# Three-layer graph attention network with edge features and log-softmax output

A Trainium2 kernel in Tile, and a series of changes to it. Each change is traced through the code, then its result is given.

The kernel handles edges in chunks of 512 and batches of four chunks; in layer 0 a Python generator, `sorter`, reorders most batches by one-hot matmuls into `px` and `pm` and stores the sorted features, stamps and keys in DRAM. In each layer the main loop scores a unit of chunks, transposes its probabilities, sums the weighted rows into `p_g` and stores partial results in `tables`, while `Picker` rebuilds picked source rows from `halves` with one-hot `hot` tiles. TensorE does the transposes and products into eight PSUM banks (two each for "a" and "x", one each for "m", "s", "p" and "g"), and ScalarE and VectorE copy them out. Generators and explicit calls fix the order in which the code writes instructions, and Tile derives the semaphores and gives each tile its slot at its first write.

## The inputs

The reference program's inputs, by name, type and shape:

~~~text
x: float32 [6250, 64]
src: int32 [206250]
dst: int32 [206250]
edge_attr_64: float32 [206250, 64]
L0_gnn_Wq: float32 [3, 64, 64]
L0_gnn_bq: float32 [3, 64]
L0_gnn_Wk: float32 [3, 64, 64]
L0_gnn_bk: float32 [3, 64]
L0_gnn_Wv: float32 [3, 64, 64]
L0_gnn_bv: float32 [3, 64]
L0_gnn_We: float32 [3, 64, 64]
L0_gnn_Ws: float32 [3, 64, 64]
L0_gnn_bs: float32 [3, 64]
L0_gnn_ln_gamma: float32 [2, 64]
L0_gnn_ln_beta: float32 [2, 64]
~~~

## The kernel

This version passes the check below. Parts that the changes do not touch are left out, as marked.

~~~python
from contextlib import ExitStack
import concourse.bass as bass
import concourse.tile as tile
from concourse import mybir
from concourse.bass import ds
from concourse.masks import make_identity
from concourse._compat import with_exitstack
F32 = mybir.dt.float32
I32 = mybir.dt.int32
BF16 = mybir.dt.bfloat16
FP16 = mybir.dt.float16
F32R = mybir.dt.float32r
AF = mybir.ActivationFunctionType
ALU = mybir.AluOpType
AX = mybir.AxisListType
ENG = mybir.EngineType
P = 128
D = 64
L = 3
T = 4
CH = T * P
BIG = 1.0e30
M_INIT = -1.0e20
NONE = 1.0e6
EPS = 1e-5
W = 32
BITS = 5
FAR = 2.0**100
GS = 4
LB = 4
FB = 4
BW = 6
BINS = 2 * LB
QUARTERS = P // W
PAIR = 2 * LB
NP = BINS * BW
GC = 16
ROWS = 8
STRIDE = W // 2
BACK = 8
PICKED = (1, 2, 2)
LEAD = 4
def slot(j):
    return j % 2 * (LB // 2) + j // 2
# ... lines 45 to 64 left out
):
    nc = tc.nc
    N = out.shape[0]
    NB = x.shape[0] // P
    NC = dst.shape[0]
    GS = 4
    groups = [(g, min(GS, NB - g)) for g in range(0, NB, GS)]
    J = -(-NC * NB // P)
    const = ctx.enter_context(tc.tile_pool(name="const", bufs=1))
    dram = ctx.enter_context(tc.tile_pool(name="dram", bufs=1, space=bass.MemoryType.DRAM))
    state = ctx.enter_context(tc.tile_pool(name="state", bufs=1))
    psum = ctx.enter_context(tc.tile_pool(name="psum", bufs=2, space=bass.MemoryType.PSUM))
    def ps(tag):
        return psum.tile([P, 512], F32, tag=tag, name=f"ps_{tag}")
    ident = const.tile([P, P], F32, name="ident")
    make_identity(nc, ident)
    wcat = const.tile([D, L, 3 * D], F32, name="wcat")
    bcat = const.tile([P, L, 3 * D], F32, name="bcat")
# ... lines 83 to 86 left out
    wq = const.tile([D, L, D], F32, name="wq")
    nc.sync.dma_start(wq, Wq.rearrange("l i o -> i l o"))
    bqT = const.tile([D, L], F32, name="bqT")
    with nc.allow_non_contiguous_dma(reason="three columns"):
        nc.scalar.dma_start(bqT, bq.rearrange("l o -> o l"))
    we = const.tile([D, L, D], F32, name="we")
    nc.sync.dma_start(we, We.rearrange("l i o -> i l o"))
    ev = const.tile([P, L, D], F32, name="ev")
    nc.sync.dma_start(ev[D:P], We.rearrange("l i o -> i l o"))
    eq = const.tile([D, L, P], F32, name="eq")
# ... lines 97 to 102 left out
    gb = const.tile([P, L - 1, 2, D], F32, name="gb")
    nc.scalar.dma_start(gb[:, :, 0, :], gamma.partition_broadcast(P))
    nc.scalar.dma_start(gb[:, :, 1, :], beta.partition_broadcast(P))
    eps = const.tile([P, 1], F32, name="eps")
    nc.vector.memset(eps, EPS)
    src_sb = const.tile([P, NC * T], I32, name="src_sb")
    nc.scalar.dma_start(src_sb, src)
    y = state.tile([P, NB, D], F32, name="y")
    nc.sync.dma_start(y, x.rearrange("(b p) d -> p b d", p=P))
    sk = state.tile([P, NB, D], F32, name="sk")
    qq = state.tile([P, NB * P], F32, name="qq")
    acc = state.tile([P, NB * P], F32, name="acc")
    meta = state.tile([P, NB, 3], F32, name="meta")
    pairs = dram.tile([P * J, 2], I32, name="pairs")
    n_pairs = const.tile([1, 1], I32, name="n_pairs")
    with tc.tile_pool(name="plan", bufs=1) as plan:
        NK = -(-NC // P)
        rows = plan.tile([P, NK, CH], I32, name="rows")
        first = plan.tile([P, NK], F32, name="first")
        last = plan.tile([P, NK], F32, name="last")
# ... lines 123 to 130 left out
        base = plan.tile([P, NB], F32, name="base")
        nc.gpsimd.iota(base, pattern=[[P, NB]], base=0, channel_multiplier=0, allow_small_or_imprecise_dtypes=True)
        chunk = plan.tile([P, NK], F32, name="chunk")
        nc.gpsimd.iota(chunk, pattern=[[P, NK]], base=0, channel_multiplier=1, allow_small_or_imprecise_dtypes=True)
        c_lo = plan.tile([P, NK], F32, name="c_lo")
        nc.vector.tensor_scalar(c_lo, chunk, -NONE, None, ALU.add)
        c_hi = plan.tile([P, NK], F32, name="c_hi")
        nc.vector.tensor_scalar(c_hi, chunk, 1.0, None, ALU.add)
        p_lo, p_hi = ps("a"), ps("s")
        for k in range(NK):
            has = plan.tile([P, NB], F32, tag="has", bufs=2, name="has")
            nc.vector.tensor_scalar(has, base, first[:, k : k + 1], None, ALU.is_gt)
            nc.vector.scalar_tensor_tensor(has, base, last[:, k : k + 1], has, ALU.is_le, ALU.mult)
            for col, p in ((c_lo, p_lo), (c_hi, p_hi)):
                m = plan.tile([P, NB], F32, tag="m", bufs=4, name="m")
                nc.vector.tensor_scalar(m, has, col[:, k : k + 1], None, ALU.mult)
                nc.tensor.transpose(p[:NB, k * P : (k + 1) * P], m, ident)
        span = plan.tile([NB, 3], F32, name="span")
# ... lines 149 to 153 left out
        ones = plan.tile([NB, P], F32, name="ones")
        nc.vector.memset(ones, 1.0)
        spread = plan.tile([NB, 2, P], F32, name="spread")
        nc.vector.tensor_scalar(spread[:, 0, :], ones, span[:, 0:1], None, ALU.mult)
        nc.vector.tensor_scalar(spread[:, 1, :], ones, span[:, 2:3], None, ALU.mult)
        upto = plan.tile([NB, NB], F32, name="upto")
# ... lines 160 to 166 left out
        end = plan.tile([P, NB], F32, name="end")
        nc.vector.tensor_copy(end, p_end[:, :NB])
        shift = plan.tile([P, NB], F32, name="shift")
        nc.vector.tensor_copy(shift, p_first[:, :NB])
        step = plan.tile([P, NB], F32, name="step")
# ... lines 172 to 174 left out
        pair = plan.tile([P, J], F32, name="pair")
        nc.gpsimd.iota(pair, pattern=[[1, J]], base=0, channel_multiplier=J, allow_small_or_imprecise_dtypes=True)
        of_b = plan.tile([P, J], F32, name="of_b")
        nc.vector.memset(of_b, 0.0)
        of_c = plan.tile([P, J], F32, name="of_c")
        nc.vector.tensor_scalar(of_c, pair, shift[:, 0:1], None, ALU.add)
        for b in range(NB - 1):
            past = plan.tile([P, J], F32, tag="past", bufs=2, name="past")
# ... lines 183 to 185 left out
        both = plan.tile([P, J, 2], I32, name="both")
# ... lines 187 to 199 left out
    def norm(pool, t, i):
        stat = pool.tile([P, NB], F32, tag="stat", name="stat", bufs=2)
        sq = pool.tile([P, NB, D], F32, tag="sq", name="sq", bufs=1)
# ... lines 203 to 206 left out
        var = pool.tile([P, NB], F32, tag="stat", name="var", bufs=2)
# ... lines 208 to 214 left out
    for layer in range(L):
        table = dram.tile([NB * P, 2 * D], F32, name=f"table{layer}")
        with tc.tile_pool(name=f"node{layer}", bufs=2) as work:
            for g, n in groups:
# ... lines 219 to 221 left out
                xT = work.tile([D, GS * P], F32, name="xT")
# ... lines 223 to 225 left out
                qT = work.tile([D, GS * P], F32, name="qT")
# ... lines 227 to 230 left out
                kv = work.tile([P, GS, 2 * D], F32, name="kv")
# ... lines 232 to 249 left out
        with tc.tile_pool(name=f"ahead{layer}", bufs=1) as ahead, tc.tile_pool(name=f"edge{layer}", bufs=2) as work:
            def load(pipe, iv):
                c = nc.values_load(
                    pairs[ds(iv, 1), 1:2],
                    engines=(ENG.SP, ENG.Pool),
                    min_val=0,
                    max_val=NC - 1,
                    skip_runtime_bounds_check_because="pairs of a block run from its first chunk to its last",
                )
                feat = pipe.intermediate_tile([P, T, 3 * D], F32, name="feat")
                to = pipe.intermediate_tile([P, CH], I32, name="to")
                idx = pipe.intermediate_tile([P, T], I32, name="idx")
                nc.gpsimd.tensor_copy(idx, src_sb[:, ds(c * T, T)])
                for t in range(T):
                    nc.gpsimd.indirect_dma_start(
                        out=feat[:, t, : 2 * D],
                        out_offset=None,
                        in_=table[:, :],
                        in_offset=bass.IndirectOffsetOnAxis(ap=idx[:, t : t + 1], axis=0),
                    )
                nc.sync.dma_start(to, dst[ds(c, 1), :].to_broadcast([P, CH]))
                nc.sync.dma_start(feat[:, :, 2 * D :], ea[ds(c, 1)].rearrange("o (t p) d -> p (o t) d", p=P))
                return feat, to, idx
            def attend(pipe, iv, loaded):
# ... lines 274 to 281 left out
                cur = work.tile([P, 3], F32, name="cur", bufs=3)
                nc.vector.tensor_copy(cur, meta[:, ds(b, 1), :])
                q = work.tile([P, P], F32, name="q", bufs=3)
# ... lines 285 to 288 left out
                featT = work.tile([P, CH], F32, name="featT")
# ... lines 290 to 292 left out
                score = work.tile([P, CH], F32, name="score")
                nc.vector.tensor_scalar(score, to, cur[:, 0:1], -BIG, ALU.not_equal, ALU.mult)
                new = work.tile([P, 2], F32, name="new", bufs=3)
# ... lines 296 to 305 left out
                neg = work.tile([P, 1], F32, name="neg", bufs=3)
                nc.vector.tensor_scalar(neg, new[:, 0:1], -1.0, None, ALU.mult)
                keep = work.tile([P, 1], F32, name="keep", bufs=3)
                nc.scalar.activation(keep, cur[:, 1:2], AF.Exp, bias=neg)
                total_p = work.tile([P, 1], F32, name="total_p", bufs=3)
                prob = work.tile([P, CH], F32, name="prob")
# ... lines 312 to 315 left out
                probT = work.tile([P, CH], F32, name="probT")
# ... lines 317 to 329 left out
        with tc.tile_pool(name=f"post{layer}", bufs=2) as work:
            inv = work.tile([P, NB], F32, name="inv", bufs=1)
            nc.vector.tensor_scalar(inv, meta[:, :, 2], 1.0e-30, None, ALU.max)
            nc.vector.reciprocal(inv, inv)
            for g, n in groups:
                w = work.tile([P, GS, P], F32, name="w")
# ... lines 336 to 344 left out
                wT = work.tile([P, GS * P], F32, name="wT")
# ... lines 346 to 360 left out
    with tc.tile_pool(name="end", bufs=1) as work:
        x0 = work.tile([P, NB, D], F32, name="x0")
        nc.sync.dma_start(x0, x.rearrange("(b p) d -> p b d", p=P))
        top = work.tile([P, NB], F32, name="top")
        nc.vector.tensor_reduce(top, y, AX.X, ALU.max)
        nc.vector.tensor_tensor(y, y, top.unsqueeze(2).to_broadcast([P, NB, D]), ALU.subtract)
        ex = work.tile([P, NB, D], F32, name="ex")
        nc.scalar.activation(ex, y, AF.Exp)
        lse = work.tile([P, NB], F32, name="lse")
# ... lines 370 to 399 left out
):
    nc = tc.nc
    N = out.shape[0]
    NB = x.shape[0] // P
    NC = dst.shape[0]
    NK = -(-NC // P)
    R = P + 2
# ... lines 407 to 420 left out
    const = ctx.enter_context(tc.tile_pool(name="const", bufs=1))
    dram = ctx.enter_context(tc.tile_pool(name="dram", bufs=1, space=bass.MemoryType.DRAM))
    state = ctx.enter_context(tc.tile_pool(name="state", bufs=1))
    psum = ctx.enter_context(tc.tile_pool(name="psum", bufs=2, space=bass.MemoryType.PSUM))
    inputs = ctx.enter_context(tc.tile_pool(name="inputs", bufs=1))
    picks = ctx.enter_context(tc.tile_pool(name="picks", bufs=3))
    feats = ctx.enter_context(tc.tile_pool(name="feats", bufs=FB))
    turns = ctx.enter_context(tc.tile_pool(name="turns", bufs=1))
    ahead = ctx.enter_context(tc.tile_pool(name="ahead", bufs=3))
    work = ctx.enter_context(tc.tile_pool(name="work", bufs=2))
    small = ctx.enter_context(tc.tile_pool(name="small", bufs=3))
    gates = ctx.enter_context(tc.tile_pool(name="gates", bufs=4 * LB))
    nodes = ctx.enter_context(tc.tile_pool(name="nodes", bufs=2))
    first_layer = ctx.enter_context(ExitStack())
    sorts = first_layer.enter_context(tc.tile_pool(name="sorts", bufs=2))
    def ps(tag):
        return psum.tile([P, 512], F32, tag=tag, name=f"ps_{tag}", bufs={"a": 2, "x": 2}.get(tag, 1))
    NT = NC // LB
    U0 = LEAD
    assert NP < NB and NT % 2 == 0 and U0 % 2 == 0
    EARLY = PICKED[0] * QUARTERS * BW
    rows_now = inputs.tile([P, NB, D], F32, name="rows_now")
    halves = {0: inputs.tile([P, EARLY, 2, D], F32R, name="halves")}
    start = turns.tile([P, NK * CH], F32, name="start")
    def placed(layer, k):
        return k < NT and (layer > 0 or k >= U0)
    def picked(layer, k):
        return PICKED[layer] if placed(layer, k) else 0
    eaS = dram.tile([NC, D, CH], F32, name="eaS")
    eaP = dram.tile([NT, P, LB * T * D], F32, name="eaP")
    toS = dram.tile([NT, P, CH], BF16, name="toS")
    keyS = dram.tile([NT // 2, 2 * QUARTERS, 2, LB, W], FP16, name="keyS")
    xts = [x] + [dram.tile([NB * P, D], F32, name=f"x{i}") for i in range(1, L)]
    HEAD = U0 * LB * T
    src_a = const.tile([P, HEAD], I32, name="src_a")
    nc.sync.dma_start(src_a, src[:, :HEAD])
    src_b = const.tile([P, NC * T], I32, name="src_b")
    loaded = {}
    def fetch(layer, k):
        c0, m = batches[k]
        feat = feats.tile([P, LB * T * 2 * D], F32, name="feat")
# ... lines 462 to 482 left out
    def indices(layer, k, c):
        c0, _ = batches[k]
        if not layer and k < U0:
            return src_a, (c0 + c) * T
        return src_b, (c0 + c) * T
    def gather_all(layer, k):
        for c in range(batches[k][1]):
            gather(layer, k, c, *indices(layer, k, c))
    pending = []
    def await_turn(layer, k):
        pending.extend((layer, k, c) for c in range(batches[k][1]))
    def release(layer, upto, copy=nc.vector.tensor_copy):
        while pending and pending[0][0] == layer and pending[0][1] * LB + pending[0][2] < upto:
            layer, k, c = pending.pop(0)
            index, i = indices(layer, k, c)
            gate = gates.tile([P, T], I32, name="gate")
            copy(gate, index[:, i : i + T])
            gather(layer, k, c, gate, 0)
    ident = const.tile([P, P], F32, name="ident")
    make_identity(nc, ident)
    count = const.tile([P, 1], F32, name="count")
    nc.gpsimd.iota(count, pattern=[[0, 1]], base=0, channel_multiplier=1, allow_small_or_imprecise_dtypes=True)
    spot = const.tile([P, T], F32, name="spot")
    nc.gpsimd.iota(spot, pattern=[[P, T]], base=2 * P + 1, channel_multiplier=1, allow_small_or_imprecise_dtypes=True)
    ruler = const.tile([P, CH], FP16, name="ruler")
    nc.gpsimd.iota(ruler, pattern=[[1, CH]], base=0, channel_multiplier=0, allow_small_or_imprecise_dtypes=True)
    rank = const.tile([P, BW], F32, name="rank")
    nc.gpsimd.iota(rank, pattern=[[P, BW]], base=0, channel_multiplier=1, allow_small_or_imprecise_dtypes=True)
    edges = const.tile([P, BINS + 1], F32, name="edges")
# ... lines 512 to 526 left out
    bqT = const.tile([D, L], F32, name="bqT")
    bkT = const.tile([D, L], F32, name="bkT")
# ... lines 529 to 531 left out
    ws = const.tile([D, L, D + 1], F32, name="ws")
    nc.scalar.dma_start(ws[:, :, :D], Ws.rearrange("l i o -> i l o"))
    sb = const.tile([P, L, D + 1], F32, name="sb")
    nc.scalar.dma_start(sb[:, :, :D], bs.partition_broadcast(P))
    def enter(g, n):
        y = rows_now[:, g : g + n]
        nc.sync.dma_start(y, x[g * P : (g + n) * P, :].rearrange("(j p) d -> p j d", p=P))
        return y
    def rows_of(g, n):
        y = nodes.tile([P, GS, D], F32, name="xr")[:, :n]
        nc.sync.dma_start(y, x[g * P : (g + n) * P, :].rearrange("(j p) d -> p j d", p=P))
        return y
# ... lines 544 to 548 left out
    spans = dram.tile([NK * P, 2], F32, name="spans")
    places = dram.tile([NC, BITS + 1, CH], BF16, name="places")
    base = const.tile([1, len(batches)], I32, name="base")
    spare_row = nodes.tile([P, 2, GS, R], F32, name="both", bufs=1).rearrange("p h j c -> p (h j c)")
    assert 5 * NC <= 4 * GS * R and NC <= GS * P
    ends = spare_row[0:1, : 2 * NC].rearrange("o (c two) -> o c two", two=2)
    span = const.tile([P, NK, 2], F32, name="span")
    low = const.tile([P, NK + 1], F32, name="low")
    tables = [dram.tile([(NB + 1) * P + BACK, R], F32, name=f"part{h}") for h in range(2)]
    empty = const.tile([P, R], F32, name="empty")
    qq = dram.tile([P, (NB + 1) * P + BACK], F32, name="qq")
    sk = state.tile([P, NB, D + 1], F32, name="sk")
    eps = const.tile([P, 1], F32, name="eps")
    def locate(k, m):
        half = CH // 2
        for i in range(2):
            at = slice(k * CH + i * half, k * CH + (i + 1) * half)
            room = nodes.tile([P, 2, GS, P], F32, name="w", bufs=1).rearrange("p h j c -> p (h j c)")
# ... lines 567 to 577 left out
    own = const.tile([P, 1], F32, name="own")
    nc.vector.tensor_copy(own, count)
    bit = const.tile([P, BITS + 1], F32, name="bit")
# ... lines 581 to 587 left out
    code = const.tile([P, LB * (BITS + 1)], F32, name="code")
# ... lines 589 to 596 left out
    codeT = const.tile([P, P], BF16, name="codeT")
    nc.vector.memset(codeT, 0.0)
    nc.vector.tensor_scalar(codeT[: LB * (BITS + 1)], pc[: LB * (BITS + 1), :P], FAR, None, ALU.mult)
    tos = [const.tile([P, CH], BF16, name=f"to{i}") for i in range(2)]
# ... lines 601 to 617 left out
    fours = sorts.tile([P, 2 * T * D], F32, name="eN", bufs=1)
# ... lines 619 to 627 left out
    def mask_out(k):
        n = min(P, NC - k * P)
        nc.vector.tensor_scalar(
            start[:n, k * CH : (k + 1) * CH], rows[k][:n], float(N), low[:n, k : k + 1], ALU.min, ALU.subtract
        )
    eq = const.tile([D, L, P], F32, name="eq")
    be = const.tile([P, L], F32, name="be")
    def widen(i):
# ... lines 636 to 638 left out
        room = sorts.tile([P, 2 * T * D], F32, name="eN", bufs=1)
# ... lines 640 to 657 left out
    def judge():
# ... lines 659 to 661 left out
        odd = nodes.tile([P, GS * P], F32, name="wT", bufs=1)[0:1].bitcast(BF16)[:, : 2 * NC]
# ... lines 663 to 693 left out
    ve = const.tile([P, L, D], F32, name="ve")
    bvb = const.tile([P, L, D], F32, name="bvb")
    gb = const.tile([P, L - 1, 2, D], F32, name="gb")
    ROW_ONE, ROW_P, ROW_H, ROW_B = BITS, BITS + 1, BITS + 2, BITS + 3
    assert NT * LB <= NC and U0 >= 1
    NG = -(-NT * LB // GC)
    few = const.tile([P, NG], F32, name="few")
    fewest = const.tile([1, NG], F32, name="fewest")
    worst = const.tile([1, 1], F32, name="worst")
    tri = const.tile([P, P], BF16, name="tri")
    ones = const.tile([P, P], BF16, name="ones")
    keyc = const.tile([P, LB], BF16, name="keyc")
    pickc = const.tile([P, LB], BF16, name="pickc")
    twice = const.tile([P, D], F32R, name="twice")
    kept = {0: const.tile([P, PAIR, QUARTERS, W], F32R, name="kept0")}
    stamps = [const.tile([P, LB * T, W], BF16, name=f"stamp{i}") for i in range(2)]
# ... lines 710 to 720 left out
    def mark(g):
# ... lines 722 to 724 left out
        S = src_b[:, c0 * T : (c0 + m) * T]
        misc = sorts.tile([P, ROWS, GC * T], BF16, name="misc")[:, :, : m * T]
        pos = sorts.tile([P, GC * T], F32, name="pos")[:, : m * T]
        spare = sorts.tile([P, 5, GC * T], F32, name="spare", bufs=1)[:, :, : m * T]
        ge = sorts.tile([P, BINS + 1, GC * T], FP16, name="ge", bufs=1)[:, :, : m * T]
# ... lines 730 to 748 left out
        counts = sorts.tile([P, BINS * GC * T], FP16, name="counts", bufs=1)[:, : BINS * n]
# ... lines 750 to 803 left out
    class Move:
# ... lines 805 to 809 left out
        def load(self, i):
            self.raw[i] = sorts.tile([P, 2 * T * D], F32, name="raw", bufs=4)
            nc.sync.dma_start(
                self.raw[i].rearrange("p (c d) -> p c d", d=D),
                ea[self.c0 + 2 * i : self.c0 + 2 * i + 2].rearrange("c (t p) d -> p (c t) d", p=P),
            )
        def part(self, i, n):
            words = self.rest[i] if n else self.raw[i]
            return words.bitcast(BF16).rearrange("p (e two) -> p e two", two=2)[:, :, 0 if n == 2 else 1]
        def prepare(self, t, i):
            if t == 1:
                self.rest[i] = sorts.tile([P, 2 * T * D], F32, name="rest", bufs=4)
                nc.vector.tensor_tensor(self.rest[i], self.raw[i], self.part(i, 0), ALU.subtract)
                if not i:
                    misc, self.pos = marks[self.c0 // GC]
                    self.at = (self.c0 % GC) * T
                    spots = slice(self.at, self.at + LB * T)
                    nc.vector.tensor_copy(self.stamp[:, :, :BITS], misc[:, :BITS, spots].rearrange("p r c -> p c r"))
                    nc.vector.tensor_copy(
                        self.stamp[:, :, ROW_P : ROW_B + 1], misc[:, BITS:, spots].rearrange("p r c -> p c r")
                    )
            elif t == 2:
                nc.vector.tensor_tensor(self.part(i, 2), self.rest[i], self.part(i, 1), ALU.subtract)
        def row(self, t, i):
            for c in range(2 * i, 2 * i + 2):
                hit = sorts.tile([P, CH], BF16, name="hit", bufs=16)
                at = self.at + c * T + t
                nc.vector.tensor_scalar(hit, ruler, self.pos[:, at : at + 1], None, ALU.is_equal)
                self.hits[t, c] = hit
        def products(self, ts):
            if not ts[0]:
                self.px = [ps("x") for _ in range(2)]
                self.pm = ps("m")
            for t in ts:
                for i in range(2):
                    for part in range(3):
                        for j in range(2):
                            nc.tensor.matmul(
                                self.px[i][j * D : (j + 1) * D, :],
                                self.part(i, part)[:, (j * T + t) * D : (j * T + t + 1) * D],
                                self.hits[t, 2 * i + j],
                                start=(t == 0 and part == 0),
                                stop=(t == T - 1 and part == 2),
                            )
            for t in ts:
                for c in range(LB):
                    nc.tensor.matmul(
                        self.pm[c * W : (c + 1) * W, :],
                        self.stamp[:, c * T + t, :],
                        self.hits[t, c],
                        start=(t == 0),
                        stop=(t == T - 1),
                    )
        def drain(self):
            self.to = sorts.tile([P, CH], BF16, name="to", bufs=1)
            nc.scalar.copy(self.to, self.pm)
            for i in range(2):
                self.eT[i] = sorts.tile([P, CH], F32, name="eT")
                nc.scalar.copy(self.eT[i], self.px[i])
            nc.scalar.dma_start(toS[self.k], self.to)
            for i in range(2):
                c = self.c0 + 2 * i
                nc.scalar.dma_start(eaS[c : c + 2].rearrange("c d e -> (c d) e"), self.eT[i])
        def across(self, i):
            pn = ps("ma"[i])
            for t in range(T):
                nc.tensor.transpose(pn[:, t * P : (t + 1) * P], self.eT[i][:, t * P : (t + 1) * P], ident)
            eN = sorts.tile([P, 2 * T * D], F32, name="eN", bufs=1)
            nc.scalar.copy(
                eN.rearrange("p (j t d) -> p t j d", j=2, d=D), pn.rearrange("p (t j d) -> p t j d", j=2, d=D)
            )
            nc.scalar.dma_start(eaP[self.k, :, 2 * i * T * D : 2 * (i + 1) * T * D], eN)
        def index(self):
            k = self.k
            pa = ps("a")
            pi = pa[:, : T * LB].rearrange("p (t c) -> p t c", t=T)
            pk = pa[:LB, 2 * P :]
            nc.tensor.matmul(pk, keyc, self.to[:, : 2 * P], start=True, stop=True)
            for t in range(T):
                nc.tensor.matmul(pi[:, t], self.to[:, t * P : (t + 1) * P], pickc, start=True, stop=True)
            nc.vector.tensor_scalar(
                src_b[:, k * LB * T : (k + 1) * LB * T].rearrange("p (c t) -> p t c", t=T),
                pi,
                float(N - 1),
                None,
                ALU.min,
            )
            key = small.tile([LB, 2 * QUARTERS, W], FP16, name="key", bufs=1)
            nc.scalar.copy(key.rearrange("c q e -> c (q e)"), pk)
            nc.scalar.dma_start(keyS[k // 2, :, k % 2].rearrange("q c e -> c q e"), key)
            coded.add(k)
    def sorter():
        ks = list(range(U0, NT)) + list(range(U0))
        moves = [Move(k, n) for n, k in enumerate(ks)]
        marked = []
        for move in moves:
            g = move.c0 // GC
            if not marked or marked[-1][0] != g:
                marked.append((g, move))
        halves = [(t, i) for t in range(T) for i in range(2)]
        for i in range(2):
# ... lines 911 to 920 left out
        yield
        marking = iter(())
        prior = None
        for n, move in enumerate(moves):
            after = moves[n + 1] if n + 1 < len(moves) else None
            if not n or moves[n - 1].c0 // GC != move.c0 // GC:
                for _ in marking:
                    pass
                marking = mark(marked.pop(0)[0]) if marked else iter(())
                at = 0
            if prior:
                prior.index()
                prior.across(0)
            if at == 8:
                next(marking, None)
            at += 1
            yield
            for half in halves[4:]:
                move.row(*half)
            move.products((0, 1))
            next(marking, None)
            at += 1
            yield
# ... lines 944 to 946 left out
            if after:
                for half in halves[:4]:
                    after.prepare(*half)
            next(marking, None)
            at += 1
            yield
# ... lines 953 to 955 left out
            move.products((2, 3))
            if after:
                for t, i in halves[4:6]:
                    after.prepare(t, i)
                    if n + 2 < len(moves):
                        moves[n + 2].load(i)
            move.drain()
            next(marking, None)
            at += 1
            yield
            prior = move
        prior.index()
        for i in range(2):
# ... lines 969 to 972 left out
        last = small.tile([1, 1], F32, name="least")
# ... lines 974 to 994 left out
    def halve(layer, most):
        for g, n in groups:
            if most and halved.get(g, 0) < layer < L and (layer - 1, g) in written:
                split(layer, g, n)
                most -= 1
    class Picker:
        def __init__(self, layer):
            self.layer = layer
            ts = range(PICKED[layer])
            self.loads = [(k, t) for k in range(U0 if not layer else 0, NT, 2) for t in ts]
            self.aims = [(k, t, i) for k, t in self.loads for i in range(QUARTERS // 2)]
            self.banks = list(self.aims)
            self.keys, self.hots = {}, {}
            self.turn = 0
        def load(self):
            while self.loads and len(self.keys) < 2:
                k, t = self.loads[0]
                if not self.layer and not {k, k + 1} <= coded:
                    return
                key = picks.tile([P, PAIR * P], FP16, name="key", bufs=2)
                nc.sync.dma_start(
                    key,
                    keyS[k // 2, t * QUARTERS : (t + 1) * QUARTERS].rearrange("q k c e -> (q k c e)").partition_broadcast(P),
                )
                self.keys[k, t] = key
                self.loads.pop(0)
        def aim(self):
            self.load()
            if not self.aims or self.aims[0][:2] not in self.keys or self.hots:
                return
            k, t, i = self.aims.pop(0)
            made = []
            for h in range(BW):
                hot = picks.tile([P, 2 * PAIR * W], F32R, name="hot", bufs=BW)
                nc.vector.tensor_scalar(
                    hot,
                    self.keys[k, t][:, 2 * i * PAIR * W : 2 * (i + 1) * PAIR * W],
                    rank[:, h : h + 1],
                    None,
                    ALU.is_equal,
                )
                made.append(hot)
            self.hots[k, t, i] = made
            if i == QUARTERS // 2 - 1:
                del self.keys[k, t]
            self.load()
        def bank(self, tag="x"):
            if not self.banks:
                return
            self.aim()
            k, t, i = self.banks.pop(0)
            made = self.hots.pop((k, t, i))
            px = ps(tag)
            for q in range(2):
                for h in range(BW):
                    b = (t * QUARTERS + 2 * i + q) * BW + h
                    assert halved[b] == self.layer
                    cols = slice(q * PAIR * W, (q + 1) * PAIR * W)
                    nc.tensor.matmul(
                        px[:, cols],
                        halves[b >= EARLY][:, b - EARLY * (b >= EARLY)].rearrange("p h d -> p (h d)"),
                        made[h][:, cols],
                        start=(h == 0),
                        stop=(h == BW - 1),
                    )
            nc.scalar.copy(
                kept[t][:, :, 2 * i : 2 * i + 2].rearrange("p c q e -> p q c e"),
                px.rearrange("p (q c e) -> p q c e", q=2, e=W),
            )
            if self.layer:
                self.aim()
        def natural(self, k, t, c, out):
            those = kept[t][:, k % 2 * LB + c].rearrange("p q e -> p (q e)")
            nc.tensor.matmul(out, those, twice, start=True, stop=True)
        def naturals(self, k, tags):
            if not picked(self.layer, k):
                return
            n = PICKED[self.layer]
            if n == 1:
                pn = ps(tags[0]).rearrange("p (k c d) -> p k c d", k=2, d=D)
            for j in range(2):
                if n > 1:
                    pn = ps(tags[j]).rearrange("p (t c d) -> p t c d", t=n, d=D)
                for t in range(n):
                    for c in range(LB):
                        self.natural(k + j, t, c, pn[:, t if n > 1 else j, c])
                found = loaded[self.layer, k + j]
                if n > 1:
                    nc.vector.tensor_copy(found[:, :, :n, 0].rearrange("p c t d -> p t c d"), pn)
                else:
                    nc.vector.tensor_copy(found[:, :, 0, 0], pn[:, j])
    def late():
        for g, n in groups + [(NB, 1)]:
# ... lines 1088 to 1092 left out
            if g == 0:
# ... lines 1094 to 1097 left out
                nc.scalar.dma_start(gb[:, :, 1, :], beta.partition_broadcast(P))
            elif g // GS < L:
                widen(g // GS)
            yield
# ... lines 1102 to 1105 left out
    def project(layer, g, n, y):
# ... lines 1107 to 1109 left out
        xT = nodes.tile([D, GS * P], F32, name="xT", bufs=1)
# ... lines 1111 to 1114 left out
        qs = nodes.tile([P, GS * P], F32, name="qs", bufs=1)
# ... lines 1116 to 1130 left out
    def norm(t, n, i, more=False):
        stat = small.tile([P, GS, nc.vector.BN_STATS_DIM], F32, name="stat")
        mv = small.tile([P, GS, nc.vector.BN_AGGR_DIM], F32, name="mv")
# ... lines 1134 to 1137 left out
        dev = small.tile([P, GS], F32, name="dev")[:, :n]
# ... lines 1139 to 1150 left out
    def finish(layer, g, n):
        at_end = g + n == NB
        both = nodes.tile([P, 2, GS, R], F32, name="both", bufs=1)
# ... lines 1154 to 1163 left out
        mm = small.tile([P, 2, GS], F32, name="mm")[:, :, :n]
        qb = sk[:, g : g + n, D].unsqueeze(1).to_broadcast([P, 2, n])
        nc.vector.tensor_tensor(mm, qb, both[:, :, :n, P], ALU.subtract)
        top = small.tile([P, GS], F32, name="top")[:, :n]
# ... lines 1168 to 1173 left out
        w = nodes.tile([P, 2, GS, P], F32, name="w", bufs=1)
# ... lines 1175 to 1182 left out
        wT = nodes.tile([P, GS * P], F32, name="wT", bufs=1)
        nc.scalar.copy(wT[:, : n * P], pt[:, : n * P])
        el = small.tile([P, 2, GS], F32, name="el")[:, :, :n]
        nc.vector.tensor_tensor(el, mm, both[:, :, :n, P + 1], ALU.mult)
        inv = small.tile([P, GS], F32, name="inv")
        has = small.tile([P, GS], F32, name="has")[:, :n]
# ... lines 1189 to 1192 left out
        vb = nodes.tile([P, GS, D], F32, name="vb", bufs=1)[:, :n]
# ... lines 1194 to 1219 left out
        top = small.tile([P, GS], F32, name="high")[:, :n]
        nc.vector.tensor_reduce(top, y, AX.X, ALU.max)
        nc.vector.tensor_tensor(y, y, top.unsqueeze(2).to_broadcast([P, n, D]), ALU.subtract)
        ex = nodes.tile([P, GS, D], F32, name="ex", bufs=1)[:, :n]
# ... lines 1224 to 1228 left out
        lse = small.tile([P, GS], F32, name="lse")
# ... lines 1230 to 1245 left out
    def advance(those=None):
        those = active if those is None else those
        for g in list(those):
            if next(g, those) is those:
                those.remove(g)
    class Unit:
        def __init__(self, layer, c, m):
            self.layer, self.c, self.m = layer, c, m
            self.rows = P if m > 1 else W
            self.q = ahead.tile([P, (LB - 1) * STRIDE + W], F32, name="q")
# ... lines 1256 to 1265 left out
        def ask(self):
            k = self.c // LB
            b = nc.values_load(
                base[0:1, k : k + 1],
                engines=(ENG.SP,),
                min_val=0,
                max_val=NB * P,
                skip_runtime_bounds_check_because="the least of a batch's nodes, NB*128 at most",
            )
            self.b = b + STRIDE * (self.c % LB)
            n = (self.m - 1) * STRIDE + W
            nc.sync.dma_start(self.q[:, :n], qq[:, ds(self.b, n)])
        def feat(self, j):
            c = self.c + j
            return loaded[self.layer, c // LB][:, c % LB]
        def across(self):
            self.featT = work.tile([P, LB, CH], F32, name="featT")
            if not self.plain:
                self.turned(True)
# ... lines 1285 to 1291 left out
        def turn(self, i):
            js = range(2 * i, min(2 * i + 2, self.m))
            if self.plain:
                for j in js:
                    pt = ps("a")
                    for t in range(T):
                        nc.tensor.transpose(
                            pt[:, t * P : (t + 1) * P], self.feat(j)[:, t].rearrange("p h d -> p (h d)"), ident
                        )
                    nc.scalar.copy(self.featT[:, j, :], pt)
                return
            n = len(js)
            pt = ps("a")[:, : n * CH // 2].rearrange("p (j t e) -> p j t e", j=n, e=P)
            for j in js:
                rows = self.feat(j)[:, :, 0].rearrange("p t d -> p (t d)")
                for t in range(0, T, 2):
                    nc.tensor.transpose(pt[:, j - js[0], t // 2], rows[:, t * D : (t + 2) * D], ident)
            featT = self.featT[:D, js[0] : js[0] + n, :].rearrange("d j (t h e) -> d j t h e", h=2, e=P)
            for h in range(2):
                nc.scalar.copy(featT[:, :, :, h, :], pt[h * D : (h + 1) * D])
        def scores(self, bank):
            n = self.rows
            self.p_s = ps(bank)
            quarters = [slice(slot(j) * W, (slot(j) + 1) * W) for j in range(n // W)]
            for j, rows in enumerate(quarters):
                nc.tensor.matmul(self.p_s[rows], codeT[:, rows], self.to, start=True, stop=(j >= self.m))
            for j, rows in enumerate(quarters[: self.m]):
                nc.tensor.matmul(
                    self.p_s[rows], self.q[:, j * STRIDE : j * STRIDE + W], self.featT[:, j, :], start=False, stop=True
                )
            if self.plain and self.k >= NT:
                self.turned(False)
            self.part = work.tile([P, R], F32, name="part", bufs=4)
            top = small.tile([P, 1], F32, name="most")
            nc.vector.tensor_reduce(top[:n], self.p_s[:n], AX.X, ALU.max)
            neg = self.part[:n, P : P + 1]
            nc.vector.tensor_scalar(neg, top[:n], -1.0, -M_INIT, ALU.mult, ALU.min)
            self.prob = work.tile([P, CH], F32, name="prob", bufs=1)
            nc.scalar.activation(
                self.prob[:n], self.p_s[:n], AF.Exp, bias=neg, accum_out=self.part[:n, P + 1 : P + 2]
            )
        def weights(self):
            n = self.rows
            p_t = ps("p").rearrange("p (t n) -> p t n", t=T)
            for t in range(T):
                nc.tensor.transpose(p_t[:, t, :n], self.prob[:n, t * P : (t + 1) * P], ident[:n, :n])
            self.probT = work.tile([P, T, P], F32, name="probT", bufs=1)
            copy = nc.vector.tensor_copy if self.layer else nc.scalar.copy
            copy(self.probT[:, :, :n], p_t[:, :, :n])
        def sums(self):
            p_g = ps("g")[:, :P]
            c = self.c % LB
            batch = loaded[self.layer, self.c // LB]
            quarters = [slice(slot(j) * W, (slot(j) + 1) * W) for j in range(self.m)]
            for t in range(T):
                for j, rows in enumerate(quarters):
                    nc.tensor.matmul(
                        p_g[rows, :].rearrange("n (h d) -> n h d", h=2),
                        self.probT[:, t, rows],
                        batch[:, c + j, t],
                        start=(t == 0),
                        stop=(t == T - 1),
                    )
            for rows in [slice(0, P)] if self.m == LB else quarters:
                nc.scalar.copy(self.part[rows, :P], p_g[rows, :])
        def store(self):
            for h in range(min(2, self.m)):
                n = (self.m - h + 1) // 2 * W
                at = slot(h) * W
                nc.sync.dma_start(
                    tables[(self.c + h) % 2][ds(self.b + STRIDE * h, n), :], self.part[at : at + n, :]
                )
    widen(0)
    first = begin(*groups[0])
    next(first)
    mask_out(0)
    rest = locate(0, U0 * LB)
    next(rest)
    release(0, LB + 1)
    next(first, None)
    next(rest)
    release(0, LB + 2)
    for _ in first:
        pass
    for _ in rest:
        pass
    release(0, LB + 3)
    nc.vector.tensor_copy(base, ends[:, ::LB, 0])
# ... lines 1380 to 1386 left out
    waiting = [begin(g, n) for g, n in groups[2:]]
    chunks = {}
    NU = len(units)
    CLOSE = NU - 5
    def ask(layer, u):
        if u < NU:
            chunks[layer, u] = Unit(layer, *units[u])
            chunks[layer, u].ask()
    rooms = [(0, k) for k in range(2, FB)]
    def serve():
        while rooms:
            layer, k = rooms[0]
            if k < len(batches):
                if not layer and placed(0, k) and k not in moved:
                    return
                fetch(layer, k)
                await_turn(layer, k)
            elif layer + 1 < L and k - len(batches) < FB:
                if not layer and k - len(batches) not in moved:
                    return
                fetch(layer + 1, k - len(batches))
            rooms.pop(0)
    def room(layer, k):
        rooms.append((layer, k))
        serve()
    def move(n):
        for _ in range(n):
            next(sorting, None)
            serve()
    class Line:
        def __init__(self, layer):
            self.layer = layer
            self.todo = list(zip(done, groups))
            self.scored = self.weighed = self.summed = self.stored = 0
        def sums(self, to):
            for u in range(self.summed, to):
                chunks[self.layer, u].sums()
                if units[u][1] == LB or u == NU - 1:
                    room(self.layer, u + FB if units[u][1] == LB else len(batches) - 1 + FB)
                self.summed = u + 1
        def weights(self, to):
            for u in range(self.weighed, to):
                chunks[self.layer, u].weights()
                self.weighed = u + 1
        def scores(self, to, bank="s"):
            for u in range(self.scored, to):
                chunks[self.layer, u].scores(bank)
                self.scored = u + 1
        def store(self):
            for u in range(self.stored, self.summed):
                chunks[self.layer, u].store()
                self.stored = u + 1
            ended = sum(units[self.stored - 1]) if self.stored else 0
            while self.todo and self.todo[0][0] <= ended:
                ending.append(finish(self.layer, *self.todo.pop(0)[1]))
    def step(n=1):
        for _ in range(n):
            advance()
    def close_up(n=1):
        step(n)
        for _ in range(n):
            advance(ending)
    ask(0, 0)
    chunks[0, 0].across()
    serve()
    for layer in range(L):
        line = Line(layer)
        def free(u, j):
            lead = 2 * LB if not layer else min(2 * LB, LB + u)
            release(layer, u * LB + j + 1 + lead, nc.scalar.copy)
        if not layer:
            picker = Picker(layer)
        for u in range(NU - 3):
            close = u >= CLOSE
            this = chunks[layer, u]
            paces = (0,) * 4 if layer else ((6, 4, 2, 2), (2,) * 4)[u] if u < 2 else (1,) * 4
            odd = u % 2 and (layer or u + 1 >= U0)
            line.store()
            if waiting:
                active.append(waiting.pop(0))
# ... lines 1467 to 1469 left out
            free(u, 1)
            close_up(3) if close else step()
            move(paces[0])
            move(paces[1])
            line.scores(u)
            if layer:
                picker.bank()
            elif odd:
                picker.bank("g")
            ask(layer, u + 1)
            chunks[layer, u + 1].across()
            close_up() if close else step()
            this.turn(1)
            free(u, 2)
            free(u, 3)
            line.weights(u)
            close_up(3) if close else step()
            move(paces[2])
            if odd:
                picker.naturals(u + 1, "ms" if layer else "s")
            if layer:
                picker.bank()
            elif not odd and u + 2 >= U0:
                picker.bank("s")
            picker.load()
            move(paces[3])
            line.sums(u)
            picker.aim()
        more = layer + 1 < L
        for _ in sorting:
            pass
        serve()
        if not layer:
            first_layer.close()
            later = ctx.enter_context(tc.tile_pool(name="later", bufs=1))
            halves[1] = later.tile([P, NB - EARLY, 2, D], F32R, name="halves1")
            kept[1] = later.tile([P, PAIR, QUARTERS, W], F32R, name="kept1")
        assert not picker.banks
        if more:
            picker = Picker(layer + 1)
            picker.aim()
        u = NU - 3
        line.sums(u - 1)
        line.weights(u - 1)
        line.scores(u)
        ask(layer, u + 1)
        chunks[layer, u + 1].across()
        full, rest = chunks[layer, u], chunks[layer, u + 1]
        line.store()
        full.turn(0)
        free(u, 0)
        free(u, 1)
        close_up()
        line.weights(u)
        close_up()
        full.turn(1)
        free(u, 2)
        free(u, 3)
        assert not pending
        line.scores(u + 1, "x")
        ask(layer, u + 2)
        last = chunks[layer, u + 2]
        last.across()
        line.sums(u)
        line.store()
        close_up()
        rest.turn(0)
        halve(layer + 1, 4)
        line.weights(u + 1)
        close_up()
        line.scores(u + 2, "x")
# ... lines 1541 to 1580 left out
def kernel_body(tc: tile.TileContext, *args):
    nc = tc.nc
    with tc.tile_pool(name="flag", bufs=1) as pool:
        irregular = pool.tile([1, 1], I32, name="irregular")
# ... lines 1585 to 1589 left out
_W = ["Wq", "bq", "Wk", "bk", "Wv", "bv", "We", "Ws", "bs", "ln_gamma", "ln_beta"]
def kernel(**inputs):
# ... lines 1592 to 1595 left out
    N, E = x.shape[0], src.shape[0]
    NP, NC = -(-N // P) * P, -(-E // CH)
    EP = NC * CH
# ... lines 1599 to 1610 left out
    args = [nc.dram_tensor(n, a.shape, mybir.dt.from_np(a.dtype), kind="ExternalInput").ap() for n, a in arrays.items()]
    args.append(nc.dram_tensor("out_0", (N, D), F32, kind="ExternalOutput").ap())
# ... lines 1613 to 1617 left out
~~~

## The check

Each version is built for the chip and then run in the instruction-level simulator with its race detector on. The run must end, and the outputs must be finite and agree with the reference within bounds. A version can fail by a data race (a PSUM bank conflict among them), a semaphore race, a deadlock, NaN or inf, wrong values, a read of memory that it has not written, or a refusal by the build. The simulator fills memory that was never written with NaN and refuses most reads of bytes that still belong to an earlier tile. Tile gives a tile its slot at its first write; tiles of one tag take their slots in the order in which the code first writes them, while other ready work may be reordered; a deadlock over slots is found when the kernel is built.

## Change 1, to the kernel above

~~~diff
--- before.py
+++ after.py
@@ -953,7 +953,7 @@
             if after:
                 for half in halves[:4]:
                     after.row(*half)
-            move.products((2, 3))
+            move.products((3,))
             if after:
                 for t, i in halves[4:6]:
                     after.prepare(t, i)
@@ -1020,7 +1020,7 @@
                 self.loads.pop(0)
         def aim(self):
             self.load()
-            if not self.aims or self.aims[0][:2] not in self.keys or self.hots:
+            if not self.aims or self.aims[0][:2] not in self.keys or len(self.hots) > (self.layer > 0):
                 return
             k, t, i = self.aims.pop(0)
             made = []
~~~

The change has the last `move.products` call of a sorter round cover only `t` 3, and lets `Picker.aim` build a second set of `hot` tiles in layers after the first. Two things are to be checked: whether `px` and `pm` receive every `t` in `range(T)` before `drain`, and whether the `BW` slots of `hot` free up in the order in which `aim` and `bank` use them.

A sorter round now calls `products` with `(0, 1)` and with `(3,)`. `row` still writes `hits[2, c]`, but no matmul reads them. `start` is set at t 0 and `stop` at t 3, so the groups in `px` and `pm` open and close normally with three of four blocks. Each `hit` is a one-hot map from an edge to its sorted column, so the columns owned by block 2, up to 128 of 512 per chunk, receive only zeros. `drain` copies those zeros to `eaS` and `toS`, and `index` derives `src_b` and `keyS` from them: edge features, stamps and sources of up to a quarter of the moved edges are lost, all as finite numbers.

In layer 0 `len(self.hots) > (self.layer > 0)` still admits one set. Later layers admit two, 12 tiles over `BW` = 6 slots. `banks` starts as a copy of `aims`, so sets are consumed in building order. The earlier set's matmuls take nothing from the waiting set, and nothing that they or the TensorE work ahead of them wait for stands on VectorE behind the waiting `hot` tiles, so the slots free in order. The missing block decides: the outputs are wrong.

Verdict: it gives wrong values.

Result: the version gave wrong values.

~~~text
output 0 (6250, 64): relative error 7.305e-01 (under 2e-2 is asked for); farthest at (3200, 49): 1.9726169109344482 for -2.3764660358428955
~~~

## Change 2, to the kernel above

~~~diff
--- before.py
+++ after.py
@@ -928,18 +928,20 @@
                     pass
                 marking = mark(marked.pop(0)[0]) if marked else iter(())
                 at = 0
+            move.products((0,))
             if prior:
                 prior.index()
                 prior.across(0)
             if at == 8:
                 next(marking, None)
             at += 1
-            yield
             for half in halves[4:]:
                 move.row(*half)
-            move.products((0, 1))
+            move.products((1,))
             next(marking, None)
             at += 1
+            yield
+            move.products((2,))
             yield
             if prior:
                 prior.across(1)
~~~

The change splits the first `move.products((0, 1))` into single calls for `t` 0, 1 and 2, starts the first before `prior.index()` and `prior.across(0)`, and shifts the yields. Two things are to be checked: whether `pn` in `across(0)` can get the "m" slot while `pm` is open, and whether each `t` enters `px` and `pm` exactly once over all `products` calls.

Tag "m" has one slot. `move.products((0,))` creates `self.pm` and its matmuls write it, so from the second round, the first with a `prior`, `pm` holds that slot before `prior.across(0)` starts. `pn = ps("ma"[0])` wants the same slot. `pm` is given up only after `nc.scalar.copy(self.to, self.pm)` in `drain`, which needs t 1, 2 and 3.

Those products are matmuls written behind the transposes into `pn`, which are matmuls too, and `tc.manual_schedule` has TensorE take its instructions in the order in which the code writes them. The transposes wait for the slot, the slot for `drain`, `drain` for the products, and the products for the transposes. Behind them `hit` fills up: four tiles for t 1, eight from `halves[4:]` and four of `after` make 16; the four `raw` slots stay with `move` and `after`.

The calls are `(0,)`, `(1,)`, `(2,)` and the unchanged `(2, 3)`, so t 2 enters `px` and `pm` twice. That second fault needs a running kernel; the circle is met first, when the kernel is built.

Verdict: it deadlocks.

Result: the version deadlocked.

~~~text
DeadlockException: Deadlock detected!
Tile ps_m_942 (needed by I-943, InstMatmult from kernel.py::876) is waiting for a slot of tag 'm' of pool 'psum' (bufs=1); all of that tag's slots are held by ps_m_915.
Tile raw_1070 (needed by I-1071, InstDMACopy from kernel.py::812) is waiting for a slot of tag 'raw' (without tag= or offset=, a tile's tag is its name) of pool 'sorts' (bufs=4); all of that tag's slots are held by raw_624, raw_626, raw_835, raw_838.
Tile hit_1029 (needed by I-1030, InstTensorScalarPtr from kernel.py::837) is waiting for a slot of tag 'hit' (without tag= or offset=, a tile's tag is its name) of pool 'sorts' (bufs=16); all of that tag's slots are held by hit_1021, hit_1023, hit_1025, hit_1027, hit_794, hit_796, hit_798, hit_800, hit_950, hit_952, hit_954, hit_956, hit_958, hit_960, hit_962, hit_964.
[cut]
~~~

## Change 3, to the kernel above

~~~diff
--- before.py
+++ after.py
@@ -871,7 +871,7 @@
                 c = self.c0 + 2 * i
                 nc.scalar.dma_start(eaS[c : c + 2].rearrange("c d e -> (c d) e"), self.eT[i])
         def across(self, i):
-            pn = ps("ma"[i])
+            pn = ps("pa"[i])
             for t in range(T):
                 nc.tensor.transpose(pn[:, t * P : (t + 1) * P], self.eT[i][:, t * P : (t + 1) * P], ident)
             eN = sorts.tile([P, 2 * T * D], F32, name="eN", bufs=1)
@@ -928,18 +928,20 @@
                     pass
                 marking = mark(marked.pop(0)[0]) if marked else iter(())
                 at = 0
+            move.products((0,))
             if prior:
                 prior.index()
                 prior.across(0)
             if at == 8:
                 next(marking, None)
             at += 1
-            yield
             for half in halves[4:]:
                 move.row(*half)
-            move.products((0, 1))
+            move.products((1,))
             next(marking, None)
             at += 1
+            yield
+            move.products((2,))
             yield
             if prior:
                 prior.across(1)
@@ -953,7 +955,7 @@
             if after:
                 for half in halves[:4]:
                     after.row(*half)
-            move.products((2, 3))
+            move.products((3,))
             if after:
                 for t, i in halves[4:6]:
                     after.prepare(t, i)
@@ -1020,12 +1022,13 @@
                 self.loads.pop(0)
         def aim(self):
             self.load()
-            if not self.aims or self.aims[0][:2] not in self.keys or self.hots:
+            if not self.aims or self.aims[0][:2] not in self.keys or len(self.hots) > (self.layer > 0):
                 return
             k, t, i = self.aims.pop(0)
             made = []
+            pool = later if self.layer and i % 2 else picks
             for h in range(BW):
-                hot = picks.tile([P, 2 * PAIR * W], F32R, name="hot", bufs=BW)
+                hot = pool.tile([P, 2 * PAIR * W], F32R, name="hot", bufs=BW)
                 nc.vector.tensor_scalar(
                     hot,
                     self.keys[k, t][:, 2 * i * PAIR * W : 2 * (i + 1) * PAIR * W],
@@ -1039,6 +1042,9 @@
                 del self.keys[k, t]
             self.load()
         def bank(self, tag="x"):
+            for _ in self.steps(tag):
+                pass
+        def steps(self, tag="x"):
             if not self.banks:
                 return
             self.aim()
@@ -1057,12 +1063,15 @@
                         start=(h == 0),
                         stop=(h == BW - 1),
                     )
+                    if h % 3 == 2:
+                        yield
             nc.scalar.copy(
                 kept[t][:, :, 2 * i : 2 * i + 2].rearrange("p c q e -> p q c e"),
                 px.rearrange("p (q c e) -> p q c e", q=2, e=W),
             )
             if self.layer:
                 self.aim()
+            yield
         def natural(self, k, t, c, out):
             those = kept[t][:, k % 2 * LB + c].rearrange("p q e -> p (q e)")
             nc.tensor.matmul(out, those, twice, start=True, stop=True)
@@ -1339,6 +1348,9 @@
             copy = nc.vector.tensor_copy if self.layer else nc.scalar.copy
             copy(self.probT[:, :, :n], p_t[:, :, :n])
         def sums(self):
+            for _ in self.adding():
+                pass
+        def adding(self):
             p_g = ps("g")[:, :P]
             c = self.c % LB
             batch = loaded[self.layer, self.c // LB]
@@ -1352,6 +1364,7 @@
                         start=(t == 0),
                         stop=(t == T - 1),
                     )
+                yield
             for rows in [slice(0, P)] if self.m == LB else quarters:
                 nc.scalar.copy(self.part[rows, :P], p_g[rows, :])
         def store(self):
@@ -1418,9 +1431,10 @@
             self.layer = layer
             self.todo = list(zip(done, groups))
             self.scored = self.weighed = self.summed = self.stored = 0
-        def sums(self, to):
+        def sums(self, to, between=iter(())):
             for u in range(self.summed, to):
-                chunks[self.layer, u].sums()
+                for _ in chunks[self.layer, u].adding():
+                    next(between, None)
                 if units[u][1] == LB or u == NU - 1:
                     room(self.layer, u + FB if units[u][1] == LB else len(batches) - 1 + FB)
                 self.summed = u + 1
@@ -1470,30 +1484,36 @@
             free(u, 1)
             close_up(3) if close else step()
             move(paces[0])
-            move(paces[1])
+            move(paces[1] if u < 2 else 0)
+            first = picker.steps("x" if layer else "g") if layer or odd else iter(())
+            if layer:
+                next(first, None)
+                next(first, None)
             line.scores(u)
-            if layer:
-                picker.bank()
-            elif odd:
-                picker.bank("g")
+            for _ in first:
+                pass
             ask(layer, u + 1)
             chunks[layer, u + 1].across()
             close_up() if close else step()
             this.turn(1)
             free(u, 2)
             free(u, 3)
+            second = picker.steps() if layer else iter(())
+            next(second, None)
+            move(0 if u < 2 else 1)
             line.weights(u)
             close_up(3) if close else step()
             move(paces[2])
             if odd:
                 picker.naturals(u + 1, "ms" if layer else "s")
-            if layer:
-                picker.bank()
-            elif not odd and u + 2 >= U0:
-                picker.bank("s")
+            next(second, None)
             picker.load()
             move(paces[3])
-            line.sums(u)
+            if not layer and not odd and u + 2 >= U0:
+                picker.bank("s")
+            line.sums(u, second)
+            for _ in second:
+                pass
             picker.aim()
         more = layer + 1 < L
         for _ in sorting:
~~~

The change spreads the sorter's `products`, the picker's `bank` and the unit's `sums` into interleaved steps, moves `across(0)` to tag "p", and gives odd `hot` sets of the layers after the first the `later` pool. Two things are to be checked: whether `px` and `pm` keep their slots and take each `t` once until `drain`, and whether two outstanding `hots` sets always occupy separate slots until their matmuls are issued.

A sorter round now calls `products` with `(0,)`, `(1,)`, `(2,)` and `(3,)`: each t once, with `px` and `pm` created only at t 0 and `stop` at t 3. `halves[4:]` gives the `hits` for t 2 and 3 before `(1,)`. `across(0)` takes "p", where it and `Unit.weights` each copy their tile out in the method that writes it, `across(1)` takes "a", and the layer 0 picker takes "g" and "s", so the "m" slot and both "x" slots stay with the move until `drain` copies them. Both `across` calls read the two `eT` slots before the next `drain` refills them.

`banks` starts as a copy of `aims`, in which `i` alternates 0, 1. In later layers at most two sets stand in `hots`; they are neighbours, so one lies in `picks` and one in `later`, six slots each. `steps` calls `aim`, pops a set, issues its 12 matmuls and then calls `aim` again; while it is suspended, the loop calls `picker.load()` but not `aim`. `for _ in first` and `for _ in second` run each generator out. A pool's next set is therefore written behind the matmuls of its previous one.

Verdict: it passes the check.

Result: the version passed the check.

## Change 4, on top of change 3

~~~diff
--- before.py
+++ after.py
@@ -871,7 +871,7 @@
                 c = self.c0 + 2 * i
                 nc.scalar.dma_start(eaS[c : c + 2].rearrange("c d e -> (c d) e"), self.eT[i])
         def across(self, i):
-            pn = ps("pa"[i])
+            pn = ps("ma"[i])
             for t in range(T):
                 nc.tensor.transpose(pn[:, t * P : (t + 1) * P], self.eT[i][:, t * P : (t + 1) * P], ident)
             eN = sorts.tile([P, 2 * T * D], F32, name="eN", bufs=1)
~~~

The change returns the PSUM tile `pn` of `Move.across(0)` from tag "p" to tag "m", with the rest of the interleaved schedule left as it is. Two things are to be checked: whether the single "m" slot is free of the current move's `pm` when `prior.across(0)` first writes `pn`, and whether `prior.eT[0]` is still held when `across(0)` transposes it.

The round begins with `move.products((0,))`, whose matmuls write `self.pm` and thereby take the only slot of tag "m". `prior.index()` follows, then `prior.across(0)`, which now asks for "m" again. `pm` is last read by `nc.scalar.copy(self.to, self.pm)` in `drain`, which needs the products for t 1, 2 and 3. In the second round, the first with a `prior`, the slot is therefore taken when `pn` is to be written.

`eT` has two slots in `sorts`, both filled by the prior `drain`, and the next write to that tag is in this move's `drain`. So `prior.eT[0]` is still held, and the transposes lack only their PSUM slot.

They close a circle. `tc.manual_schedule` has TensorE take its matmuls in the order in which the code writes them, and a transpose is one. The transposes wait for the one "m" slot; it waits for `drain`; `drain` waits for `(1,)`, `(2,)` and `(3,)`; these stand behind the transposes. The `hit` tag stalls in turn with 4 + 8 + 4 = 16 tiles held. No slot can free.

Verdict: it deadlocks.

Result: the version deadlocked.

~~~text
DeadlockException: Deadlock detected!
Tile ps_m_926 (needed by I-927, InstMatmult from kernel.py::876) is waiting for a slot of tag 'm' of pool 'psum' (bufs=1); all of that tag's slots are held by ps_m_899.
Tile raw_1038 (needed by I-1039, InstDMACopy from kernel.py::812) is waiting for a slot of tag 'raw' (without tag= or offset=, a tile's tag is its name) of pool 'sorts' (bufs=4); all of that tag's slots are held by raw_624, raw_626, raw_819, raw_822.
Tile hit_1013 (needed by I-1014, InstTensorScalarPtr from kernel.py::837) is waiting for a slot of tag 'hit' (without tag= or offset=, a tile's tag is its name) of pool 'sorts' (bufs=16); all of that tag's slots are held by hit_1005, hit_1007, hit_1009, hit_1011, hit_794, hit_796, hit_798, hit_800, hit_934, hit_936, hit_938, hit_940, hit_942, hit_944, hit_946, hit_948.
[cut]
~~~

## Change 5, on top of change 3

~~~diff
--- before.py
+++ after.py
@@ -955,7 +955,7 @@
             if after:
                 for half in halves[:4]:
                     after.row(*half)
-            move.products((3,))
+            move.products((2, 3))
             if after:
                 for t, i in halves[4:6]:
                     after.prepare(t, i)
@@ -1022,7 +1022,7 @@
                 self.loads.pop(0)
         def aim(self):
             self.load()
-            if not self.aims or self.aims[0][:2] not in self.keys or len(self.hots) > (self.layer > 0):
+            if not self.aims or self.aims[0][:2] not in self.keys or self.hots:
                 return
             k, t, i = self.aims.pop(0)
             made = []
~~~

The change widens the sorter round's last `move.products` call from `t` 3 to `t` 2 and 3, and makes `Picker.aim` wait until `hots` is empty in every layer. Two things are to be checked: whether each `t` is added to `px` and `pm` exactly once per move, and whether `hots` holds the entry that `steps` pops each time, with `first` and `second` interleaved.

The version it starts from calls `move.products((0,))`, `((1,))` and `((2,))` early in the round and `((3,))` last. The last call now covers `(2, 3)`, while `move.products((2,))` stays. `start` is set only at t 0, so the second pass for t 2 adds onto the first. Every sorted column whose edge lies in block 2 ends in `px` with twice its features and in `pm` with twice its stamp, up to 128 of 512 columns per chunk.

`drain` copies both to `eaS` and `toS`. The doubled stamp also feeds `index`, so `src_b` and `keyS` name other sources; `float(N - 1)` with `ALU.min` caps `src_b`.

For `hots`, `aim` builds a set only when none stands. `steps` calls `aim`, pops its entry, issues its matmuls and calls `aim` again after the copy. `first` is run to its end before `second` is created, so the set that closes `first` is the one `second` pops; while `second` is suspended, the loop calls the picker's `load` and, at odd `u`, `naturals`, and neither touches `hots`. In layer 0 the test admits one set as before, so the entry is there each time. The doubled block remains, and the outputs are wrong with finite values.

Verdict: it gives wrong values.

Result: the version gave wrong values.

~~~text
output 0 (6250, 64): relative error 4.439e-01 (under 2e-2 is asked for); farthest at (353, 35): 3.8819773197174072 for -0.7918543815612793
~~~
